# A change to a kernel

A Trainium2 kernel in raw Bass for eight cores. Each change is traced through the code before it is run; then its result is given, and at the end why.

## The inputs

From the reference program:

~~~python
kernel_name = 'mk_metaformer_d1_conv_nhwc512_r4_8652d1'
~~~

The reference program's inputs, by name, type and shape, before any split over the cores:

~~~text
x: float32 [32, 56, 56, 128]
L0_conv_w1: float32 [1, 1, 128, 64]
L0_conv_g1: float32 [64]
L0_conv_b1: float32 [64]
L0_conv_m1: float32 [64]
L0_conv_v1: float32 [64]
L0_conv_w2: float32 [3, 3, 2, 64]
L0_conv_g2: float32 [64]
L0_conv_b2: float32 [64]
L0_conv_m2: float32 [64]
L0_conv_v2: float32 [64]
L0_conv_w3: float32 [1, 1, 64, 128]
L0_conv_g3: float32 [128]
L0_conv_b3: float32 [128]
L0_conv_m3: float32 [128]
L0_conv_v3: float32 [128]
L0_ffn_Wa: float32 [3, 40, 40]
L0_ffn_ba: float32 [3, 40]
L0_ffn_Ws: float32 [3, 40, 40]
L0_ffn_bs: float32 [3, 40]
~~~

## The kernel

This version passes the check below. Parts that the changes do not touch are left out, as marked.

~~~python
from contextlib import ExitStack
import numpy as np
import concourse.bass as bass
from concourse import mybir
F32 = mybir.dt.float32
BF16 = mybir.dt.bfloat16
ALU = mybir.AluOpType
ACT = mybir.ActivationFunctionType
AX_X = mybir.AxisListType.X
P = 128
CORES = 8
BATCH_ALL, HEIGHT, WIDTH, C = 32, 56, 56, 128
BATCH = BATCH_ALL // CORES
CM = 64
HALF = CM // 2
PAIRS = BATCH // 2
NJ, NQ = 7, 8
NPAIR = (NJ + 1) // 2
NK, NO = 4, 2
RING = HEIGHT // (NK * NO)
GROUPS = PAIRS * RING
NT = NJ * P
NH = NT // NO
WPAD = 2
WROW = NJ * NQ * 2
WSLOT = WPAD + WROW
WLEN = RING * NK * WSLOT + 2 * WPAD
WIN_ROWS = (1, 2, 0, 3)
GE = 40
UNITS = 3
U0 = GE + 1
U1 = GE + 2
FW = 32
FB = UNITS * FW
NB = 3
NOUT = 6
YROWS = 32
YSTEP = 11
NIBBLE = 16
BN_EPS = 0.001
LN1_EPS, LN2_EPS = 1e-6, 1e-5
ROUND = float(2 ** 23)
BIG = float(2 ** 100)
F_NIB, F_HI, F_MID, F_LO, F_ONE, F_OFF = 0, 9, 15, 19, 21, 24
BEHIND = 5
ACT_TILES, ACT_FIRST, FIRST = 3, 2, 5
BASE_TILES, LAST_TILES, LAST = 1, 0, 4
LAST_FREE = 3
FIRST_TILES = 4
WARM = 7
KEEP_WARM = 5
STEPS = GROUPS + 12
FILLED, DRAINS, LAST_ROWS, LAST_CONV = 6, 14, 17, 19
N_VAR = 1
N_LN = N_VAR + 4
N_RS = 3
N_FEAT = 17
F_READ = 5
N_PICK = 2
N_POST = 8
K_ID, K_W16, K_IOTA, K_EPS, K_NHALF, K_PART = 0, 128, 176, 192, 206, 207
K_END = K_PART + 3
E_BN = K_END
E_W1 = E_BN + 4 * 4
EARLY = E_W1 + CM
# ... lines 66 to 70 left out
LATE = L_L2 + (2 * NB - 1) * YROWS
def build(nc, x, early, late, out):
    ctx = ExitStack()
    with ctx:
        def sb(name, shape, dt=F32):
            return ctx.enter_context(nc.sbuf_tensor(name, shape, dt))
        def sem(name):
            return ctx.enter_context(nc.semaphore(name))
# ... lines 79 to 86 left out
        l1_sb = late_sb[0:UNITS * U0, L_L1:L_L2].rearrange("p (s n) -> p s n", s=2)
# ... lines 88 to 109 left out
        o_sb = sb("o_sb", [P, RING, NJ, C])
# ... lines 111 to 113 left out
        rs_sb = sb("rs_sb", [P, RING, 4, 2 * NJ])
# ... lines 115 to 131 left out
        h0_sb = sb("h0_sb", [UNITS * U0, 3, 4 * P])
        h1_sb = sb("h1_sb", [UNITS * U1, 5 * P])
        yt_sb = sb("yt_sb", [NB * YROWS, P])
        both = sb("both", [P, 2, NJ, 3, 2])
# ... lines 136 to 141 left out
        pt = ctx.enter_context(nc.psum_tensor("pt", [P, 1024], F32))
        p3 = ctx.enter_context(nc.psum_tensor("p3", [P, 1024], F32))
        p1 = ctx.enter_context(nc.psum_tensor("p1", [P, 512], F32))
        p2 = ctx.enter_context(nc.psum_tensor("p2", [P, 512], F32))
        ph0 = ctx.enter_context(nc.psum_tensor("ph0", [P, 512], F32))
        pm = ctx.enter_context(nc.psum_tensor("pm", [P, 512], F32))
        ph1 = pm
        pyt = p1[0:NB * YROWS, 0:P]
        py = pt[:, NT:NT + NB * YROWS]
        early_loaded = sem("early_loaded")
# ... lines 152 to 165 left out
        rs_steps = sem("rs_steps")
# ... lines 167 to 175 left out
        feat_steps = sem("feat_steps")
# ... lines 177 to 180 left out
        h1_psum = sem("h1_psum")
        h1_ready = sem("h1_ready")
        yt_psum = sem("yt_psum")
        yt_ready = sem("yt_ready")
        y_psum = sem("y_psum")
        base_ready = sem("base_ready")
        base_act_ready = sem("base_act_ready")
        z_act_ready = sem("z_act_ready")
        pick_steps = sem("pick_steps")
        post_steps = sem("post_steps")
        BN3_DIAG = 3
        CONV3_SETUP = BN3_DIAG + 1 + 2 * NO
        N_SETUP = CONV3_SETUP + 9 + UNITS + 2
        N_BN = 5
        N_CLEARED = 7
        BN_SCALE1, BN_SCALE2, BN_SCALE3 = 0, 2, 3
        def at(g, count, stage, *part):
            if 0 <= g < count:
                stage(g, *part)
        def base_tiles(g):
            return LAST_TILES if g >= GROUPS - LAST else BASE_TILES
        def act_tiles(g):
            return ACT_FIRST if 1 <= g < FIRST else ACT_TILES
        def feature_rows(g):
            return (p2 if g >= GROUPS - LAST_FREE else ph0)[0:FB, 0:NB * P // 2].bitcast(BF16)
        def layer0_bank(g, c):
            if c == 2 and g == GROUPS - 1:
                return p3[:, 0:512]
            return p3[:, 512:1024] if c == 1 and g >= GROUPS - LAST_FREE else ph0
        def layer1_rows(g, c):
            if c == 2 and g == GROUPS - 1:
                return p2[0:UNITS * U1, 2 * P:3 * P]
            first, n = ((0, 2 * P), (2 * P, 2 * P), (0, P))[c]
            return ph1[0:UNITS * U1, first:first + n]
        with nc.Block() as block:
            @block.sync
            def _(sp):
                def load(g):
                    pair, v = divmod(g, RING)
                    if g >= RING:
                        sp.wait_ge(x1_steps, 2 * (g - RING + 1))
                    if g == 0:
                        sp.dma_start(x_sb[:, v, 0:FIRST_TILES].rearrange("p j c -> p (j c)"), x[g, :, 0:C * FIRST_TILES]).then_inc(x_begun, 16)
                        sp.dma_start(x_sb[:, v, FIRST_TILES:NJ].rearrange("p j c -> p (j c)"), x[g, :, C * FIRST_TILES:NT]).then_inc(x_loaded[v], 16)
                        return
                    if g == 1:
                        sp.wait_ge(x_begun, 16)
                    elif g < 5:
                        sp.wait_ge(x_loaded[g - 2], 16)
                    if g == 4:
                        sp.dma_start(late_sb[:], late).then_inc(late_loaded, 16)
                    sp.dma_start(x_sb[:, v].rearrange("p j c -> p (j c)"), x[g]).then_inc(x_loaded[v], 16)
                def copy_rows(g):
                    pair, v = divmod(g, RING)
                    sp.wait_ge(win_ready, 2 * g + 2)
                    k = NK * v
                    n = NK - 1 if v == RING - 1 else NK
                    sp.dma_start(win[CM:CM + HALF, :, WSLOT * (k + 1):WSLOT * (k + 1 + n)],
                                 win[HALF:CM, :, WSLOT * k:WSLOT * (k + n)]).then_inc(rows_copied[v], 16)
                    n = 1 if v == 0 else 0
                    sp.dma_start(win[CM + HALF:P, :, WSLOT * (k - 1 + n):WSLOT * (k + NK - 1)],
                                 win[0:HALF, :, WSLOT * (k + n):WSLOT * (k + NK)]).then_inc(rows_copied[v], 16)
                def store(g):
                    pair, v = divmod(g, RING)
                    sp.wait_ge(post_steps, N_POST * (g + 1))
                    sp.dma_start(out[g], o_sb[:, v].rearrange("p j c -> p (j c)")).then_inc(out_stored[v], 16)
                for step in range(STEPS):
                    if step < FILLED:
                        at(step, GROUPS, load)
                        at(step - 4, GROUPS, copy_rows)
                    elif step < DRAINS:
                        at(step, GROUPS, load)
                        at(step - 4, GROUPS, copy_rows)
                        at(step - 11, GROUPS, store)
                    else:
                        at(step - 4, GROUPS, copy_rows)
                        at(step - 11, GROUPS, store)
                for v in range(RING):
                    sp.wait_ge(out_stored[v], 16 * PAIRS)
            @block.tensor
            def _(pe):
                def warm_up(_):
                    for n in range(WARM):
                        nc.tensor.matmul(pm[:].rearrange("p (n c) -> p n c", c=P), ones[:], ones[:, None, :].to_broadcast([P, 4, P]),
                                         start=True, stop=True)
                def keep_warm(_):
                    nc.tensor.matmul(pm[:, 0:2 * P].rearrange("p (n c) -> p n c", c=P), ones[:], ones[:, None, :].to_broadcast([P, 2, P]),
                                     start=True, stop=True)
# ... lines 269 to 271 left out
                def spread_conv3(_):
                    pe.wait_ge(setup_steps, BN3_DIAG)
                    nc.tensor.matmul(p3[:, 0:2 * C], ones[:], diag[:], start=True, stop=True).then_inc(bn3_psum, 1)
                def transpose(g):
                    v = g % RING
                    pe.wait_ge(z_ready, g + 1)
                    pe.wait_ge(z_act_ready, g + 1)
                    if g >= 1:
                        pe.wait_ge(zt_ready, g)
                    shown = g - 8
                    if shown >= 0:
                        pe.wait_ge(pick_steps, N_PICK * shown + 1)
                    for j in range(NJ):
                        last = nc.tensor.transpose(pt[:, P * j:P * j + P], z_sb[:, v, j], ident)
                    last.then_inc(zt_psum, 1)
                def conv1(g):
                    v = g % RING
                    pe.wait_ge(zt_ready, g + 1)
                    if g >= 1:
                        pe.wait_ge(win_ready, 2 * g)
                    shown = min(g - 7, GROUPS - 1)
                    if shown >= 0:
                        pe.wait_ge(yt_ready, shown + 1)
                    for h in range(2):
                        for o in range(NO):
# ... lines 297 to 300 left out
                    last.then_inc(c1_psum, 1)
                def conv2(g, dx):
                    pair, v = divmod(g, RING)
                    if dx == 0:
# ... lines 305 to 323 left out
                def conv3(g):
                    v = g % RING
                    pe.wait_ge(h2_ready, 2 * (g + 1))
                    if g == 0:
                        pe.wait_ge(setup_steps, CONV3_SETUP)
                    if g >= 1:
                        pe.wait_ge(x1_steps, 2 * g - 1)
                    for j in range(NJ):
                        for o in range(NO):
                            last = nc.tensor.matmul(p3[CM * o:CM * o + CM, P * j:P * j + P], h2_sb[:, j, o], w3_sb[:, o],
                                                    start=True, stop=True)
                    last.then_inc(c3_psum, 1)
# ... lines 336 to 348 left out
                def cols(c):
                    return (0, 2 * P) if c < 2 else (2 * P, P)
                def layer0(g, c):
                    v = g % RING
                    if c == 0:
# ... lines 354 to 365 left out
                    last.then_inc(h0_psum, 1)
                def layer1(g, c):
                    if c == 0 and g >= 1:
                        pe.wait_ge(h1_ready, 2 * g)
                    if c == 2 and g < GROUPS - 1:
                        pe.wait_ge(h1_ready, 2 * g + 1)
                    pe.wait_ge(h0_ready, 3 * g + c + 1)
                    lo, n = cols(c)
                    for p in range(2):
                        last = nc.tensor.matmul(layer1_rows(g, c), l1_sb[:, p], h0_sb[:, c, n * p:n * p + n],
                                                start=(p == 0), stop=(p == 1))
                    last.then_inc(h1_psum, 1)
                def layer2(g):
                    v = g % RING
                    pe.wait_ge(h1_ready, 2 * g + 2)
                    if g >= 1:
                        pe.wait_ge(yt_ready, g)
                    newest = min(g + 6, GROUPS - 1)
                    if newest >= 0:
                        pe.wait_ge(win_ready, 2 * (newest + 1))
                    for c, b in ((0, 0), (0, 1), (2, 2), (1, 0), (1, 1)):
                        w = l2_sb[:, 2 * b + (c if b < 2 else 0)]
                        last = nc.tensor.matmul(pyt[YROWS * b:YROWS * (b + 1)], w, h1_sb[:, 2 * P * c + P * (b % 2):2 * P * c + P * (b % 2) + P],
                                                start=(c != 1), stop=(c != 0), skip_group_check=True)
                    last.then_inc(yt_psum, 1)
                def outputs(g):
                    v = g % RING
                    pe.wait_ge(yt_ready, g + 1)
                    if g >= 1:
                        pe.wait_ge(pick_steps, N_PICK * (g - 1) + 1)
                    t = min(g + 7, GROUPS - 1)
                    if t >= 0:
                        pe.wait_ge(zt_ready, t + 1)
                    nc.tensor.transpose(py, yt_sb[:], ident[0:NB * YROWS, 0:NB * YROWS]).then_inc(y_psum, 1)
                for step in range(STEPS):
                    if step < FILLED:
# ... lines 402 to 406 left out
                        at(step - 2, KEEP_WARM, keep_warm)
                        at(step - 2, GROUPS, conv1)
                        at(step - 5, GROUPS, conv3)
                    elif step < LAST_ROWS:
                        if step > FILLED:
                            at(step - 3, GROUPS, conv1)
                        at(step - 5, GROUPS, conv2, 0)
                        at(step - 8, GROUPS, features)
                        at(step - 9, GROUPS, layer1, 2)
                        at(step - 10, GROUPS, outputs)
                        at(step - 5, GROUPS, conv2, 1)
                        at(step - 5, GROUPS, conv2, -1)
                        at(step - 9, GROUPS, layer2)
                        at(step - 8, GROUPS, layer0, 0)
                        at(step - 2, GROUPS, transpose)
                        at(step - 8, GROUPS, layer1, 0)
                        at(step - 8, GROUPS, layer0, 1)
                        at(step - 2, KEEP_WARM, keep_warm)
                        at(step - 5, GROUPS, conv3)
                        at(step - 8, GROUPS, layer0, 2)
                        at(step - 8, GROUPS, layer1, 1)
                    elif step < LAST_CONV + 1:
                        at(step - 8, GROUPS, features)
                        at(step - 3, GROUPS, conv1)
                        at(step - 5, GROUPS, conv2, 0)
                        at(step - 10, GROUPS, outputs)
                        at(step - 9, GROUPS, layer1, 2)
                        at(step - 8, GROUPS, layer0, 0)
                        at(step - 5, GROUPS, conv2, 1)
                        at(step - 2, GROUPS, transpose)
                        at(step - 5, GROUPS, conv2, -1)
                        at(step - 9, GROUPS, layer2)
                        at(step - 8, GROUPS, layer0, 1)
                        at(step - 8, GROUPS, layer1, 0)
                        at(step - 5, GROUPS, conv3)
                        at(step - 8, GROUPS, layer0, 2)
                        at(step - 8, GROUPS, layer1, 1)
                    else:
                        if step == LAST_CONV + 1:
                            at(step - 10, GROUPS, outputs)
                        at(step - 8, GROUPS, features)
                        at(step - 9, GROUPS, layer1, 2)
                        at(step - 8, GROUPS, layer0, 0)
                        at(step - 8, GROUPS, layer0, 1)
                        if step > LAST_CONV + 1:
                            at(step - 8, GROUPS, layer0, 2)
                            at(step - 10, GROUPS, outputs)
                        at(step - 9, GROUPS, layer2)
                        at(step - 8, GROUPS, layer1, 0)
                        if step == LAST_CONV + 1:
                            at(step - 8, GROUPS, layer0, 2)
                        at(step - 8, GROUPS, layer1, 1)
            @block.scalar
            def _(act):
                act.dma_start(early_sb[:], early).then_inc(early_loaded, 16)
                act.wait_ge(warm_ready, 1)
                nc.scalar.activation(warm[:], warm[:], ACT.Sqrt)
                def zt_out(g):
                    v = g % RING
                    act.wait_ge(zt_psum, g + 1)
                    if g >= RING:
                        act.wait_ge(c1_psum, g - RING + 1)
                    nc.scalar.copy(zt_sb[:, v].rearrange("p j t -> p (j t)"), pt[:, 0:NT]).then_inc(zt_ready, 1)
                def win_out(g, h):
                    v = g % RING
                    if h == 0:
                        act.wait_ge(c1_psum, g + 1)
                        if g == 0:
                            act.wait_ge(bn_folded, N_BN)
                            act.wait_ge(rings_cleared, N_CLEARED)
                        if g >= RING - 1:
                            act.wait_ge(c2_psum, g - RING + 2)
                    block = slice(CM * h, CM * h + CM)
                    dst = win[0:CM, h, WSLOT * NK * v:WSLOT * NK * (v + 1)].rearrange("p (k a) -> p k a", a=WSLOT)[:, :, WPAD:]
                    nc.scalar.activation(dst, p1[block, 0:NH].rearrange("p (a k) -> p k a", k=NK), ACT.Relu,
                                         scale=bn_scale[block, BN_SCALE1 + h:BN_SCALE1 + h + 1],
                                         bias=bn_bias[block, BN_SCALE1 + h:BN_SCALE1 + h + 1]).then_inc(win_ready, 1)
                def h2_out(g, o):
                    v = g % RING
                    if o == 0:
                        act.wait_ge(c2_psum, g + 1)
                        if g >= 1:
                            act.wait_ge(c3_psum, g)
                    rows = slice(CM * o, CM * o + CM)
                    nc.scalar.activation(h2_sb[rows, :, o].rearrange("p j (a k) -> p j a k", k=NK),
                                         p2[rows, 0:NH].rearrange("p (k j a) -> p j a k", k=NK, j=NJ), ACT.Relu,
                                         scale=bn_scale[rows, BN_SCALE2:BN_SCALE2 + 1],
                                         bias=bn_bias[rows, BN_SCALE2:BN_SCALE2 + 1]).then_inc(h2_ready, 1)
                def normalise_act(g, part):
                    v = g % RING
                    if part == 0:
                        act.wait_ge(rs_steps, N_RS * (g + 1))
                        if g >= RING:
                            act.wait_ge(x1_steps, 2 * (g - RING + 1))
                    for j in range(1) if part == 0 else range(1, act_tiles(g)):
                        last = nc.scalar.activation(z_sb[:, v, j], x_sb[:, v, j], ACT.Identity,
                                                    scale=rs_sb[:, v, 0, j:j + 1], bias=rs_sb[:, v, 1, j:j + 1])
                    if part == 1:
                        last.then_inc(z_act_ready, 1)
                def base_act(g, part):
                    v = g % RING
                    w = (v + BEHIND) % RING
                    if part == 0 and base_tiles(g) > 0:
                        act.wait_ge(rs_steps, N_RS * (g + BEHIND + 1))
                        act.wait_ge(feat_steps, N_FEAT * g + F_READ)
                    half = (base_tiles(g) + 1) // 2
                    for j in range(half) if part == 0 else range(half, base_tiles(g)):
                        nc.scalar.activation(o_sb[:, v, j], o_sb[:, v, j], ACT.Identity,
                                             scale=rs_sb[:, w, 2, NJ + j:NJ + j + 1],
                                             bias=rs_sb[:, w, 1, NJ + j:NJ + j + 1]).then_inc(base_act_ready, 1)
                def ft_out(g):
                    v = g % RING
                    act.wait_ge(ft_psum, g + 1)
                    if g >= 2:
                        act.wait_ge(h0_psum, 3 * (g - 1))
                    nc.scalar.copy(ft_sb[:, g % 2], feature_rows(g)).then_inc(ft_ready, 1)
                def h0_out(g, c):
                    v = g % RING
                    n = 4 * P if c < 2 else 2 * P
                    act.wait_ge(h0_psum, 3 * g + c + 1)
                    if g >= 1:
                        act.wait_ge(h1_psum, 3 * (g - 1) + c + 1)
                    nc.scalar.activation(h0_sb[:, c, 0:n], layer0_bank(g, c)[0:UNITS * U0, 0:n], ACT.Relu).then_inc(h0_ready, 1)
                def h1_out(g, part):
                    lo, n = ((0, 4 * P), (4 * P, P))[part]
                    act.wait_ge(h1_psum, 3 * g + 2 + part)
                    if g >= 1:
                        act.wait_ge(yt_psum, g)
                    nc.scalar.activation(h1_sb[:, lo:lo + n], layer1_rows(g, 2) if part == 1 else ph1[0:UNITS * U1, 0:n], ACT.Relu).then_inc(h1_ready, 1)
                def yt_out(g):
                    v = g % RING
                    act.wait_ge(yt_psum, g + 1)
                    if g >= 1:
                        act.wait_ge(y_psum, g)
                    nc.scalar.copy(yt_sb[:], pyt).then_inc(yt_ready, 1)
                def roots(n):
                    w = n % RING
                    act.wait_ge(ln_steps, N_LN * n + N_VAR)
                    nc.scalar.activation(std[:], veps[:, w], ACT.Sqrt).then_inc(std_ready, 1)
                for step in range(STEPS):
# ... lines 547 to 552 left out
                        at(step - 2, GROUPS, zt_out)
                        at(step - 5, GROUPS, h2_out, 0)
                        at(step - 5, GROUPS, h2_out, 1)
                    elif step < LAST_ROWS:
                        at(step - 2, GROUPS, normalise_act, 0)
                        at(step - 9, GROUPS, h1_out, 0)
                        at(step - 2, GROUPS, normalise_act, 1)
                        at(step - 8, GROUPS, ft_out)
                        at(step - 3, GROUPS, win_out, 0)
                        at(step - 9, GROUPS, h1_out, 1)
                        at(step - 3, GROUPS, win_out, 1)
                        at(step - 5, GROUPS, h2_out, 0)
                        at(step - 8, GROUPS, h0_out, 0)
                        at(step - 5, GROUPS, h2_out, 1)
                        at(step - 2, GROUPS, zt_out)
                        at(step - 1, GROUPS + BEHIND, roots)
                        at(step - 9, GROUPS, yt_out)
                        at(step - 8, GROUPS, base_act, 0)
                        at(step - 8, GROUPS, base_act, 1)
                        at(step - 8, GROUPS, h0_out, 1)
                        at(step - 8, GROUPS, h0_out, 2)
                    else:
                        at(step - 3, GROUPS, win_out, 0)
                        at(step - 8, GROUPS, base_act, 0)
                        at(step - 8, GROUPS, base_act, 1)
                        at(step - 9, GROUPS, h1_out, 0)
                        at(step - 8, GROUPS, ft_out)
                        at(step - 2, GROUPS, normalise_act, 0)
                        at(step - 2, GROUPS, normalise_act, 1)
                        at(step - 9, GROUPS, h1_out, 1)
                        at(step - 8, GROUPS, h0_out, 0)
                        at(step - 3, GROUPS, win_out, 1)
                        at(step - 5, GROUPS, h2_out, 0)
                        at(step - 5, GROUPS, h2_out, 1)
                        at(step - 2, GROUPS, zt_out)
                        at(step - 1, GROUPS + BEHIND, roots)
                        at(step - 8, GROUPS, h0_out, 1)
                        at(step - 9, GROUPS, yt_out)
                        at(step - 8, GROUPS, h0_out, 2)
            @block.gpsimd
            def _(pool):
                nc.gpsimd.memset(ones[:], 1.0).then_inc(rings_cleared, 1)
# ... lines 595 to 612 left out
                def scales(n):
                    w = n % RING
                    pool.wait_ge(ln_steps, N_LN * (n + 1))
                    nc.gpsimd.tensor_scalar(rs_sb[:, w, 3].rearrange("p (n j) -> p n j", n=2), stats[:, w, :, 0:NJ, 1], -1.0, 1.0,
                                            ALU.mult, ALU.mult).then_inc(rs_steps, 1)
                    nc.gpsimd.tensor_scalar(rs_sb[:, w, 2], rs_sb[:, w, 0], 1.0, 1.0, ALU.mult, ALU.add).then_inc(rs_steps, 1)
                    pool.wait_ge(rs_steps, N_RS * n + 1)
                    nc.gpsimd.tensor_tensor(rs_sb[:, w, 1], rs_sb[:, w, 0], rs_sb[:, w, 3], ALU.mult).then_inc(rs_steps, 1)
                def base_pool(g, part):
                    v = g % RING
                    w = (v + BEHIND) % RING
                    if part == 0:
                        pool.wait_ge(rs_steps, N_RS * (g + BEHIND + 1))
                        pool.wait_ge(feat_steps, N_FEAT * g + F_READ)
                    first = base_tiles(g)
                    half = (first + NJ) // 2
                    for j in range(first, half) if part == 0 else range(half, NJ):
                        last = nc.gpsimd.tensor_scalar(o_sb[:, v, j], o_sb[:, v, j], rs_sb[:, w, 2, NJ + j:NJ + j + 1],
                                                       rs_sb[:, w, 1, NJ + j:NJ + j + 1], ALU.mult, ALU.add)
                    if part == 1:
                        last.then_inc(base_ready, 1)
                def normalise(g):
                    v = g % RING
                    pool.wait_ge(rs_steps, N_RS * (g + 1))
                    if g >= RING:
                        pool.wait_ge(x1_steps, 2 * (g - RING + 1))
                    pool.nop(nofuse=True)
                    for j in range(act_tiles(g), NJ):
                        last = nc.gpsimd.tensor_scalar(z_sb[:, v, j], x_sb[:, v, j], rs_sb[:, v, 0, j:j + 1],
                                                       rs_sb[:, v, 1, j:j + 1], ALU.mult, ALU.add)
                    last.then_inc(z_ready, 1)
# ... lines 644 to 668 left out
            def _(dve):
# ... lines 670 to 672 left out
                def fold_conv3(_):
                    dve.wait_ge(bn_folded, N_BN)
                    nc.vector.tensor_scalar(diag[:, 0:C], ident, bn_scale[:, BN_SCALE3:BN_SCALE3 + 1], None, ALU.mult).then_inc(setup_steps, 1)
                    nc.vector.tensor_scalar(diag[:, C:2 * C], ident, bn_bias[:, BN_SCALE3:BN_SCALE3 + 1], None, ALU.mult).then_inc(setup_steps, 1)
                def split_conv3(_):
                    k = BN3_DIAG
                    dve.wait_ge(late_loaded, 16)
                    dve.wait_ge(rings_cleared, N_CLEARED)
                    dve.wait_ge(bn3_psum, 1)
                    nc.vector.tensor_tensor(w3_sb[:], w3_raw[:, None, :].to_broadcast([P, NO, C]),
                                            p3[:, None, 0:C].to_broadcast([P, NO, C]), ALU.mult).then_inc(setup_steps, 1)
                    dve.wait_ge(setup_steps, k + 1)
                    for o in range(NO):
                        row = CM * (1 - o)
                        nc.vector.tensor_copy(w3_sb[row:row + 1, o], p3[row:row + 1, C:2 * C]).then_inc(setup_steps, 1)
                        nc.vector.memset(h2_sb[row:row + 1, :, o], 1.0).then_inc(setup_steps, 1)
# ... lines 689 to 718 left out
                def pair_of(tiles, i):
                    if 2 * i + 1 < NJ:
                        return tiles[:, 2 * i:2 * i + 2].rearrange("p t c -> p c t")
                    return tiles[:, 2 * i, :, None].to_broadcast([P, C, 2])
                def stats1(g, i):
                    pair, v = divmod(g, RING)
                    if g == 0 and i == 0:
                        dve.wait_ge(x_begun, 16)
                    if i == (FIRST_TILES // 2 if g == 0 else 0):
                        dve.wait_ge(x_loaded[v], 16 * (pair + 1))
                    last = nc.vector.bn_stats(stats[:, v, 0, 2 * i:2 * i + 2].rearrange("p t s -> p (t s)"), pair_of(x_sb[:, v], i))
                    if i == NPAIR - 1:
                        last.then_inc(stats1_taken, 1)
                def stats2(g, i):
                    v = g % RING
                    if i == 0:
                        dve.wait_ge(x1_steps, 2 * (g + 1))
                    last = nc.vector.bn_stats(stats[:, (v + BEHIND) % RING, 1, 2 * i:2 * i + 2].rearrange("p t s -> p (t s)"),
                                              pair_of(o_sb[:, v], i))
                    if i == NPAIR - 1:
                        last.then_inc(stats2_taken, 1)
                def moments(n):
                    w = n % RING
                    if n == 0:
                        dve.wait_ge(early_loaded, 16)
                    dve.wait_ge(stats1_taken, min(n, GROUPS - 1) + 1)
                    if n >= BEHIND:
                        dve.wait_ge(stats2_taken, n - BEHIND + 1)
                    if n >= RING:
                        dve.wait_ge(z_ready, n - RING + 1)
                        dve.wait_ge(z_act_ready, n - RING + 1)
                    nc.vector.scalar_tensor_tensor(veps[:, w].rearrange("p (n j) -> p n j", n=2), stats[:, w, :, 0:NJ, 2], 1.0 / C,
                                                   eps.rearrange("p (n j) -> p n j", n=2), ALU.mult, ALU.add).then_inc(ln_steps, 1)
                def inverse(n, part):
# ... lines 753 to 763 left out
                    else:
                        dve.wait_ge(ln_steps, k + 3)
                        old = n - RING - BEHIND
                        if old >= 0:
                            dve.wait_ge(base_ready, old + 1)
                            dve.wait_ge(base_act_ready, sum(base_tiles(n) for n in range(old + 1)))
                        nc.vector.scalar_tensor_tensor(rs_sb[:, w, 0], near_one[:], 1.5, inv[:], ALU.add, ALU.mult).then_inc(ln_steps, 1)
                def residual(g, part):
                    pair, v = divmod(g, RING)
                    z = z_sb[:, v].rearrange("p j c -> p (j c)")
                    if part == 0:
                        dve.wait_ge(c3_psum, g + 1)
                        nc.vector.tensor_tensor(z, p3[:, 0:NT], z, ALU.add).then_inc(x1_steps, 1)
                    else:
                        dve.wait_ge(x1_steps, 2 * g + 1)
                        if g >= RING:
                            dve.wait_ge(out_stored[v], 16 * pair)
                        nc.vector.scalar_tensor_tensor(o_sb[:, v].rearrange("p j c -> p (j c)"), z, 0.0, x_sb[:, v].rearrange("p j c -> p (j c)"),
                                                       ALU.max, ALU.add).then_inc(x1_steps, 1)
# ... lines 783 to 788 left out
                    def spread(ap, n):
                        return ap[:, :, :, None].to_broadcast([P, NJ, ap.shape[2], n])
                    def each(ap, n):
                        return ap[:, :, None].to_broadcast([P, NJ, n])
# ... lines 793 to 840 left out
                def post(g, part):
# ... lines 842 to 867 left out
                    elif part in (6, 7):
                        n, lo = ((0, 32), (1, 36))[part - 6]
                        dve.wait_ge(post_steps, k + part - 1)
                        if part == 6:
                            dve.wait_ge(base_ready, g + 1)
                            dve.wait_ge(base_act_ready, sum(base_tiles(n) for n in range(g + 1)))
                        o = o_sb[:, v, :, lo:lo + NIBBLE]
                        nc.vector.scalar_tensor_tensor(o, hot[:, :, n], 2.0, o, ALU.mult, ALU.add).then_inc(post_steps, 1)
                    else:
# ... lines 877 to 1028 left out
def _constants():
    k = np.zeros((P, K_END), np.float32)
    k[:, K_ID:K_ID + P] = np.eye(P)
    k[:, K_W16:K_W16 + 48] = np.tile(np.arange(-16, 0), 3)
    k[:, K_IOTA:K_IOTA + 16] = np.arange(1, 17)
    k[:, K_EPS:K_EPS + NJ] = LN1_EPS
    k[:, K_EPS + NJ:K_EPS + 2 * NJ] = LN2_EPS
    k[:, K_NHALF] = -0.5
    for row, part in _feature_parts():
        for t in range(UNITS):
            k[FW * t + row, K_PART + part] = 1.0
    return k
def _feature_parts():
    rows = [(F_NIB + 3 * a + n, n) for a in range(3) for n in range(3)]
    rows += [(F_HI + 3 * a + n, n) for a in range(2) for n in range(3)]
    rows += [(F_MID + 2 * a + n, n) for a in range(2) for n in range(2)]
    rows += [(F_LO + a, 0) for a in range(2)]
    rows += [(F_ONE + n, n) for n in range(3)]
    rows += [(F_OFF + a, 0) for a in range(2)]
    return rows
# ... lines 1049 to 1066 left out
def _place(inputs):
    f = {n.replace("L0_conv_", "").replace("L0_ffn_", ""): np.asarray(a) for n, a in inputs.items()}
    W, bias = (f["Wa"], f["Ws"]), (f["ba"], f["bs"])
    bn = np.zeros((P, 4, 4), np.float32)
    for n, part in enumerate("gbmv"):
        p1, p2, p3 = f[part + "1"], f[part + "2"], f[part + "3"]
        bn[:, n, 0] = np.tile(p1[:HALF], 4)
        bn[:, n, 1] = np.tile(p1[HALF:], 4)
        bn[:, n, 2] = np.tile(p2, 2)
# ... lines 1076 to 1084 left out
    l0 = np.tile(_layer0(W, bias).transpose(2, 0, 1, 3), (UNITS, 1, 1, 1))
# ... lines 1086 to 1092 left out
        def head(t, m, row, which):
            l2[t, :GE, m, row] = W[p][2][which]
            l2[t, GE + p, m, row] = bias[p][2][which]
        last = GE - 1
# ... lines 1097 to 1109 left out
    for first, part in ((0, _constants()), (E_BN, bn), (E_W1, f["w1"].reshape(C, CM))):
        early[:, first:first + part.size // P] = part.reshape(P, -1)
    w3 = np.tile(f["w3"].reshape(CM, C), (NO, 1))
    for first, rows, part in ((L_V2, P, v2), (L_W3, P, w3), (L_L0, FB, l0), (L_L1, UNITS * U0, l1), (L_L2, UNITS * U1, l2)):
        late[:rows, first:first + part.size // rows] = part.reshape(rows, -1)
    return {"early": early, "late": late}
IMAGE_DIMS = (PAIRS, 2, RING, NK, NO, NJ, NQ, C)
GROUP_ORDER = (0, 2, 4, 6, 1, 3, 5, 7)
def _to_groups(images):
    return np.ascontiguousarray(images.reshape(IMAGE_DIMS).transpose(GROUP_ORDER)).reshape(GROUPS, P, NT)
def _from_groups(groups):
    dims = [IMAGE_DIMS[d] for d in GROUP_ORDER]
    return groups.reshape(dims).transpose(np.argsort(GROUP_ORDER)).reshape(BATCH, HEIGHT, WIDTH, C)
def kernel(**inputs):
    import concourse.bacc as bacc
    from concourse.bass_utils import run_bass_kernel_spmd as run
    nc = bacc.Bacc("TRN2", target_bir_lowering=False, num_devices=CORES)
    weights = {f"{n}_dram": a for n, a in _place({n: a for n, a in inputs.items() if n != "x"}).items()}
    x = np.asarray(inputs["x"]).reshape(CORES, BATCH, HEIGHT, WIDTH, C)
    per_core = [{"x_dram": _to_groups(x[core]), **weights} for core in range(CORES)]
    args = [nc.dram_tensor(n, a.shape, mybir.dt.from_np(a.dtype), kind="ExternalInput").ap() for n, a in per_core[0].items()]
    args.append(nc.dram_tensor("out_dram", (GROUPS, P, NT), F32, kind="ExternalOutput").ap())
    build(nc, *args)
    results = run(nc, per_core, core_ids=list(range(CORES))).results
    return np.concatenate([_from_groups(r["out_dram"]) for r in results], axis=0)
~~~

## The check

Each version is built for the chip and then run in the instruction-level simulator with its race detector on. The run must end, and the outputs must be finite and agree with the reference within bounds. A version can fail by a data race, a semaphore race, a deadlock, NaN or inf, wrong values, a read of memory that it has not written, or a refusal by the build. The simulator fills memory that was never written with NaN and refuses most reads of bytes that still belong to an earlier tile. The race detector takes semaphore waits and drains, with what follows from them, as order. Queue order serves between TensorE's matmuls and transposes, except in the row-tile case below; on another engine it does not order a compute instruction's write after an earlier compute instruction's read, whatever the distance. It also counts as data races, when nothing orders them, two engines on one PSUM bank and 32-partition quadrant, reads included; two matmuls from different row tiles of one tiling mode into one bank and quadrant; and two Pool instructions in which different Q7 cores both read or both write the same 16 partitions, the cores being counted from each operand's start partition. A wait on an engine's compute instruction covers its earlier compute instructions. Most reads of SBUF or PSUM bytes last written under another tensor's name are refused, padding included.

## Change 1, to the kernel above

~~~diff
--- before.py
+++ after.py
@@ -34,6 +34,7 @@
 FB = UNITS * FW
 NB = 3
 NOUT = 6
+H1_COL = (0, 3 * P, 2 * P)
 YROWS = 32
 YSTEP = 11
 NIBBLE = 16
@@ -44,13 +45,12 @@
 F_NIB, F_HI, F_MID, F_LO, F_ONE, F_OFF = 0, 9, 15, 19, 21, 24
 BEHIND = 5
 ACT_TILES, ACT_FIRST, FIRST = 3, 2, 5
-BASE_TILES, LAST_TILES, LAST = 1, 0, 4
 LAST_FREE = 3
 FIRST_TILES = 4
 WARM = 7
 KEEP_WARM = 5
 STEPS = GROUPS + 12
-FILLED, DRAINS, LAST_ROWS, LAST_CONV = 6, 14, 17, 19
+FILLED, DRAINS, LAST_CONV = 6, 14, 19
 N_VAR = 1
 N_LN = N_VAR + 4
 N_RS = 3
@@ -145,7 +145,6 @@
         p2 = ctx.enter_context(nc.psum_tensor("p2", [P, 512], F32))
         ph0 = ctx.enter_context(nc.psum_tensor("ph0", [P, 512], F32))
         pm = ctx.enter_context(nc.psum_tensor("pm", [P, 512], F32))
-        ph1 = pm
         pyt = p1[0:NB * YROWS, 0:P]
         py = pt[:, NT:NT + NB * YROWS]
         early_loaded = sem("early_loaded")
@@ -184,7 +183,6 @@
         yt_ready = sem("yt_ready")
         y_psum = sem("y_psum")
         base_ready = sem("base_ready")
-        base_act_ready = sem("base_act_ready")
         z_act_ready = sem("z_act_ready")
         pick_steps = sem("pick_steps")
         post_steps = sem("post_steps")
@@ -197,8 +195,6 @@
         def at(g, count, stage, *part):
             if 0 <= g < count:
                 stage(g, *part)
-        def base_tiles(g):
-            return LAST_TILES if g >= GROUPS - LAST else BASE_TILES
         def act_tiles(g):
             return ACT_FIRST if 1 <= g < FIRST else ACT_TILES
         def feature_rows(g):
@@ -207,11 +203,9 @@
             if c == 2 and g == GROUPS - 1:
                 return p3[:, 0:512]
             return p3[:, 512:1024] if c == 1 and g >= GROUPS - LAST_FREE else ph0
-        def layer1_rows(g, c):
-            if c == 2 and g == GROUPS - 1:
-                return p2[0:UNITS * U1, 2 * P:3 * P]
-            first, n = ((0, 2 * P), (2 * P, 2 * P), (0, P))[c]
-            return ph1[0:UNITS * U1, first:first + n]
+        def layer1_rows(c):
+            bank, first, n = ((p1, 0, 2 * P), (pm, 2 * P, 2 * P), (pm, P, P))[c]
+            return bank[0:UNITS * U1, first:first + n]
         with nc.Block() as block:
             @block.sync
             def _(sp):
@@ -289,6 +283,8 @@
                     pe.wait_ge(zt_ready, g + 1)
                     if g >= 1:
                         pe.wait_ge(win_ready, 2 * g)
+                    if g >= 6:
+                        pe.wait_ge(h1_ready, 2 * (g - 6) + 1)
                     shown = min(g - 7, GROUPS - 1)
                     if shown >= 0:
                         pe.wait_ge(yt_ready, shown + 1)
@@ -366,13 +362,15 @@
                     last.then_inc(h0_psum, 1)
                 def layer1(g, c):
                     if c == 0 and g >= 1:
+                        pe.wait_ge(yt_ready, g)
+                    if c == 1 and g >= 1:
                         pe.wait_ge(h1_ready, 2 * g)
-                    if c == 2 and g < GROUPS - 1:
+                    if c == 2:
                         pe.wait_ge(h1_ready, 2 * g + 1)
                     pe.wait_ge(h0_ready, 3 * g + c + 1)
                     lo, n = cols(c)
                     for p in range(2):
-                        last = nc.tensor.matmul(layer1_rows(g, c), l1_sb[:, p], h0_sb[:, c, n * p:n * p + n],
+                        last = nc.tensor.matmul(layer1_rows(c), l1_sb[:, p], h0_sb[:, c, n * p:n * p + n],
                                                 start=(p == 0), stop=(p == 1))
                     last.then_inc(h1_psum, 1)
                 def layer2(g):
@@ -385,7 +383,7 @@
                         pe.wait_ge(win_ready, 2 * (newest + 1))
                     for c, b in ((0, 0), (0, 1), (2, 2), (1, 0), (1, 1)):
                         w = l2_sb[:, 2 * b + (c if b < 2 else 0)]
-                        last = nc.tensor.matmul(pyt[YROWS * b:YROWS * (b + 1)], w, h1_sb[:, 2 * P * c + P * (b % 2):2 * P * c + P * (b % 2) + P],
+                        last = nc.tensor.matmul(pyt[YROWS * b:YROWS * (b + 1)], w, h1_sb[:, H1_COL[c] + P * (b % 2):H1_COL[c] + P * (b % 2) + P],
                                                 start=(c != 1), stop=(c != 0), skip_group_check=True)
                     last.then_inc(yt_psum, 1)
                 def outputs(g):
@@ -407,55 +405,37 @@
                         at(step - 2, KEEP_WARM, keep_warm)
                         at(step - 2, GROUPS, conv1)
                         at(step - 5, GROUPS, conv3)
-                    elif step < LAST_ROWS:
+                    elif step < LAST_CONV:
                         if step > FILLED:
                             at(step - 3, GROUPS, conv1)
                         at(step - 5, GROUPS, conv2, 0)
-                        at(step - 8, GROUPS, features)
-                        at(step - 9, GROUPS, layer1, 2)
-                        at(step - 10, GROUPS, outputs)
                         at(step - 5, GROUPS, conv2, 1)
                         at(step - 5, GROUPS, conv2, -1)
                         at(step - 9, GROUPS, layer2)
+                        at(step - 8, GROUPS, features)
+                        at(step - 2, GROUPS, transpose)
                         at(step - 8, GROUPS, layer0, 0)
-                        at(step - 2, GROUPS, transpose)
-                        at(step - 8, GROUPS, layer1, 0)
-                        at(step - 8, GROUPS, layer0, 1)
                         at(step - 2, KEEP_WARM, keep_warm)
                         at(step - 5, GROUPS, conv3)
+                        at(step - 9, GROUPS, outputs)
+                        at(step - 8, GROUPS, layer0, 1)
+                        at(step - 8, GROUPS, layer1, 0)
                         at(step - 8, GROUPS, layer0, 2)
                         at(step - 8, GROUPS, layer1, 1)
-                    elif step < LAST_CONV + 1:
+                        at(step - 8, GROUPS, layer1, 2)
+                    else:
+                        at(step - 9, GROUPS, layer2)
                         at(step - 8, GROUPS, features)
-                        at(step - 3, GROUPS, conv1)
-                        at(step - 5, GROUPS, conv2, 0)
-                        at(step - 10, GROUPS, outputs)
-                        at(step - 9, GROUPS, layer1, 2)
-                        at(step - 8, GROUPS, layer0, 0)
-                        at(step - 5, GROUPS, conv2, 1)
-                        at(step - 2, GROUPS, transpose)
-                        at(step - 5, GROUPS, conv2, -1)
-                        at(step - 9, GROUPS, layer2)
-                        at(step - 8, GROUPS, layer0, 1)
-                        at(step - 8, GROUPS, layer1, 0)
-                        at(step - 5, GROUPS, conv3)
-                        at(step - 8, GROUPS, layer0, 2)
-                        at(step - 8, GROUPS, layer1, 1)
-                    else:
-                        if step == LAST_CONV + 1:
-                            at(step - 10, GROUPS, outputs)
-                        at(step - 8, GROUPS, features)
-                        at(step - 9, GROUPS, layer1, 2)
                         at(step - 8, GROUPS, layer0, 0)
                         at(step - 8, GROUPS, layer0, 1)
-                        if step > LAST_CONV + 1:
+                        if step == GROUPS + 7:
                             at(step - 8, GROUPS, layer0, 2)
-                            at(step - 10, GROUPS, outputs)
-                        at(step - 9, GROUPS, layer2)
                         at(step - 8, GROUPS, layer1, 0)
-                        if step == LAST_CONV + 1:
+                        if step < GROUPS + 7:
                             at(step - 8, GROUPS, layer0, 2)
                         at(step - 8, GROUPS, layer1, 1)
+                        at(step - 8, GROUPS, layer1, 2)
+                        at(step - 9, GROUPS, outputs)
             @block.scalar
             def _(act):
                 act.dma_start(early_sb[:], early).then_inc(early_loaded, 16)
@@ -482,7 +462,6 @@
                                          scale=bn_scale[block, BN_SCALE1 + h:BN_SCALE1 + h + 1],
                                          bias=bn_bias[block, BN_SCALE1 + h:BN_SCALE1 + h + 1]).then_inc(win_ready, 1)
                 def h2_out(g, o):
-                    v = g % RING
                     if o == 0:
                         act.wait_ge(c2_psum, g + 1)
                         if g >= 1:
@@ -498,22 +477,11 @@
                         act.wait_ge(rs_steps, N_RS * (g + 1))
                         if g >= RING:
                             act.wait_ge(x1_steps, 2 * (g - RING + 1))
-                    for j in range(1) if part == 0 else range(1, act_tiles(g)):
+                    for j in range(act_tiles(g) - 1) if part == 0 else range(act_tiles(g) - 1, act_tiles(g)):
                         last = nc.scalar.activation(z_sb[:, v, j], x_sb[:, v, j], ACT.Identity,
                                                     scale=rs_sb[:, v, 0, j:j + 1], bias=rs_sb[:, v, 1, j:j + 1])
                     if part == 1:
                         last.then_inc(z_act_ready, 1)
-                def base_act(g, part):
-                    v = g % RING
-                    w = (v + BEHIND) % RING
-                    if part == 0 and base_tiles(g) > 0:
-                        act.wait_ge(rs_steps, N_RS * (g + BEHIND + 1))
-                        act.wait_ge(feat_steps, N_FEAT * g + F_READ)
-                    half = (base_tiles(g) + 1) // 2
-                    for j in range(half) if part == 0 else range(half, base_tiles(g)):
-                        nc.scalar.activation(o_sb[:, v, j], o_sb[:, v, j], ACT.Identity,
-                                             scale=rs_sb[:, w, 2, NJ + j:NJ + j + 1],
-                                             bias=rs_sb[:, w, 1, NJ + j:NJ + j + 1]).then_inc(base_act_ready, 1)
                 def ft_out(g):
                     v = g % RING
                     act.wait_ge(ft_psum, g + 1)
@@ -528,11 +496,11 @@
                         act.wait_ge(h1_psum, 3 * (g - 1) + c + 1)
                     nc.scalar.activation(h0_sb[:, c, 0:n], layer0_bank(g, c)[0:UNITS * U0, 0:n], ACT.Relu).then_inc(h0_ready, 1)
                 def h1_out(g, part):
-                    lo, n = ((0, 4 * P), (4 * P, P))[part]
-                    act.wait_ge(h1_psum, 3 * g + 2 + part)
+                    lo, n, first = ((0, 2 * P, 0), (2 * P, 3 * P, P))[part]
+                    act.wait_ge(h1_psum, 3 * g + (1, 3)[part])
                     if g >= 1:
                         act.wait_ge(yt_psum, g)
-                    nc.scalar.activation(h1_sb[:, lo:lo + n], layer1_rows(g, 2) if part == 1 else ph1[0:UNITS * U1, 0:n], ACT.Relu).then_inc(h1_ready, 1)
+                    nc.scalar.activation(h1_sb[:, lo:lo + n], (p1, pm)[part][0:UNITS * U1, first:first + n], ACT.Relu).then_inc(h1_ready, 1)
                 def yt_out(g):
                     v = g % RING
                     act.wait_ge(yt_psum, g + 1)
@@ -553,42 +521,36 @@
                         at(step - 2, GROUPS, zt_out)
                         at(step - 5, GROUPS, h2_out, 0)
                         at(step - 5, GROUPS, h2_out, 1)
-                    elif step < LAST_ROWS:
-                        at(step - 2, GROUPS, normalise_act, 0)
-                        at(step - 9, GROUPS, h1_out, 0)
+                    elif step < LAST_CONV:
+                        if step == FILLED:
+                            at(step - 2, GROUPS, normalise_act, 0)
+                        at(step - 3, GROUPS, win_out, 0)
+                        at(step - 3, GROUPS, win_out, 1)
                         at(step - 2, GROUPS, normalise_act, 1)
+                        at(step - 5, GROUPS, h2_out, 0)
                         at(step - 8, GROUPS, ft_out)
-                        at(step - 3, GROUPS, win_out, 0)
-                        at(step - 9, GROUPS, h1_out, 1)
-                        at(step - 3, GROUPS, win_out, 1)
-                        at(step - 5, GROUPS, h2_out, 0)
+                        at(step - 5, GROUPS, h2_out, 1)
                         at(step - 8, GROUPS, h0_out, 0)
-                        at(step - 5, GROUPS, h2_out, 1)
                         at(step - 2, GROUPS, zt_out)
-                        at(step - 1, GROUPS + BEHIND, roots)
                         at(step - 9, GROUPS, yt_out)
-                        at(step - 8, GROUPS, base_act, 0)
-                        at(step - 8, GROUPS, base_act, 1)
-                        at(step - 8, GROUPS, h0_out, 1)
-                        at(step - 8, GROUPS, h0_out, 2)
-                    else:
-                        at(step - 3, GROUPS, win_out, 0)
-                        at(step - 8, GROUPS, base_act, 0)
-                        at(step - 8, GROUPS, base_act, 1)
-                        at(step - 9, GROUPS, h1_out, 0)
-                        at(step - 8, GROUPS, ft_out)
-                        at(step - 2, GROUPS, normalise_act, 0)
-                        at(step - 2, GROUPS, normalise_act, 1)
-                        at(step - 9, GROUPS, h1_out, 1)
-                        at(step - 8, GROUPS, h0_out, 0)
-                        at(step - 3, GROUPS, win_out, 1)
-                        at(step - 5, GROUPS, h2_out, 0)
-                        at(step - 5, GROUPS, h2_out, 1)
-                        at(step - 2, GROUPS, zt_out)
                         at(step - 1, GROUPS + BEHIND, roots)
                         at(step - 8, GROUPS, h0_out, 1)
+                        at(step - 8, GROUPS, h1_out, 0)
+                        at(step - 8, GROUPS, h0_out, 2)
+                        at(step - 1, GROUPS, normalise_act, 0)
+                        at(step - 8, GROUPS, h1_out, 1)
+                    else:
                         at(step - 9, GROUPS, yt_out)
-                        at(step - 8, GROUPS, h0_out, 2)
+                        at(step - 8, GROUPS, ft_out)
+                        at(step - 8, GROUPS, h0_out, 0)
+                        at(step - 8, GROUPS, h0_out, 1)
+                        at(step - 1, GROUPS + BEHIND, roots)
+                        if step == GROUPS + 7:
+                            at(step - 8, GROUPS, h0_out, 2)
+                        at(step - 8, GROUPS, h1_out, 0)
+                        if step < GROUPS + 7:
+                            at(step - 8, GROUPS, h0_out, 2)
+                        at(step - 8, GROUPS, h1_out, 1)
             @block.gpsimd
             def _(pool):
                 nc.gpsimd.memset(ones[:], 1.0).then_inc(rings_cleared, 1)
@@ -624,9 +586,8 @@
                     if part == 0:
                         pool.wait_ge(rs_steps, N_RS * (g + BEHIND + 1))
                         pool.wait_ge(feat_steps, N_FEAT * g + F_READ)
-                    first = base_tiles(g)
-                    half = (first + NJ) // 2
-                    for j in range(first, half) if part == 0 else range(half, NJ):
+                    half = NJ // 2
+                    for j in range(half) if part == 0 else range(half, NJ):
                         last = nc.gpsimd.tensor_scalar(o_sb[:, v, j], o_sb[:, v, j], rs_sb[:, w, 2, NJ + j:NJ + j + 1],
                                                        rs_sb[:, w, 1, NJ + j:NJ + j + 1], ALU.mult, ALU.add)
                     if part == 1:
@@ -766,7 +727,6 @@
                         old = n - RING - BEHIND
                         if old >= 0:
                             dve.wait_ge(base_ready, old + 1)
-                            dve.wait_ge(base_act_ready, sum(base_tiles(n) for n in range(old + 1)))
                         nc.vector.scalar_tensor_tensor(rs_sb[:, w, 0], near_one[:], 1.5, inv[:], ALU.add, ALU.mult).then_inc(ln_steps, 1)
                 def residual(g, part):
                     pair, v = divmod(g, RING)
@@ -870,7 +830,6 @@
                         dve.wait_ge(post_steps, k + part - 1)
                         if part == 6:
                             dve.wait_ge(base_ready, g + 1)
-                            dve.wait_ge(base_act_ready, sum(base_tiles(n) for n in range(g + 1)))
                         o = o_sb[:, v, :, lo:lo + NIBBLE]
                         nc.vector.scalar_tensor_tensor(o, hot[:, :, n], 2.0, o, ALU.mult, ALU.add).then_inc(post_steps, 1)
                     else:
~~~

### Trace

1. The diff, hunk by hunk.
 - `H1_COL` is added: column starts 0, 384, 256 in `h1_sb`.
 - `BASE_TILES`, `LAST_TILES`, `LAST`, `LAST_ROWS`, `ph1`, `base_act_ready`, `base_tiles`, `base_act` go, with two DVE waits on `base_act_ready`.
 - `layer1_rows(c)`: c=0 to p1[0:256], c=1 to pm[256:512], c=2 to pm[128:256].
 - `conv1` gains a wait on `h1_ready`; `layer1` has its waits changed.
 - `layer2` reads `h1_sb` through `H1_COL`.
 - The PE and ACT step lists are reordered: `outputs` moves to step-9, `layer1(…,2)` and both `h1_out` to step-8, `normalise_act` part 0 to step-1.
 - `normalise_act` splits its tiles differently; `h1_out` reads p1, then pm[128:512]; Pool's base takes all seven tiles.

2. Sizes. BATCH=4, PAIRS=2, RING=7, GROUPS=14, STEPS=26, GROUPS+7=21. `layer2(13)` and `outputs(13)` fall at step 22; `features(13)`, `layer0(13)`, `layer1(13)` at 21; `conv1(13)` at 16; `conv3(13)` at 18, the last step of `step < LAST_CONV`; `roots(18)` at 19, listed in the else branch. No group is lost from the printed lists.

3. Layout. `h1_out` part 0 copies p1[0:256] to h1 0:256. Part 1 copies pm[128:512] to h1 256:640: c=2 (pm 128:256) lands at 256:384, c=1 (pm 256:512) at 384:640. `H1_COL[1]`=384 with b=0,1 reads 384:512 and 512:640; `H1_COL[2]`=256, b=2, reads 256:384. The tensor has 5·128=640 columns and 126 partitions. Values and written ranges match.

4. p1 is now shared by conv1, layer1 c=0 and `pyt`. At step 8, `conv1(5)` fills p1 and `win_out(5)` reads it; `layer2(-1)` does not run, so does anything hold `layer1(0,0)` back? It waits `h0_ready` ≥ 1, produced by `h0_out(0,0)`, which ACT issues after both `win_out(5)` in step 8. A wait on an engine's compute instruction covers its earlier compute instructions, so that read is ordered.
 At step 9, `layer2(0)` waits `win_ready` ≥ 2·7=14, which is `win_out(6)`, the last conv1. In general newest = s-3.

5. The other edges on p1. `yt_out(g-1)` reads `pyt`; `layer1(g,0)` waits `yt_ready` ≥ g, exactly that. `h1_out(g,0)` reads p1; the next PE write is `conv1(g+6)` in the next step, waiting `h1_ready` ≥ 2g+1. For conv1(6) at step 9 that is 1, which is `h1_out(0,0)`. After conv1 ends, the next writer is `layer2(g)`, waiting `h1_ready` ≥ 2g+2. Between, PE writes ph0, p3, pm or pt. The bank × quadrant rule of the Trainium skill's PSUM page is therefore met for p1.

6. pm. `layer1(g,1)` waits `h1_ready` ≥ 2g, so `h1_out(g-1,1)` has left the bank. `layer1(g,2)` follows on PE, and ACT reads pm only after `h1_psum` ≥ 3g+3. Could c=2's `start` spoil c=1? The PSUM page says `first_mm` clears bits over the bank, not data; c=1's two matmuls are already issued and nothing accumulates there later. `keep_warm` writes pm[0:256], last at step 6, before `layer1(0,1)` at step 8. Clean.

7. has_written in p1: `layer1(g,0)` issues p=0 and p=1 back to back. `layer2` issues its five matmuls with nothing between; c=0 starts quadrants 0 and 1, c=1 adds to them, b=2 has its own quadrant. Accumulation is intact.

8. pt and py share a bank. `outputs(s-9)` comes after `transpose(s-2)` and waits `zt_ready` ≥ t+1 with t=min(g+7,13)=s-2 while transposes run: exactly that transpose's read. `transpose(8)` at step 10 waits `pick_steps` ≥ 1 for group 0, and the latest outputs before it is `outputs(0)` of step 9. `outputs(g)` also waits the pick of g-1. Old and new positions both agree with these constants.

9. ph0. `features(g)` follows `layer1(g-1,2)`, which waits `h0_ready` ≥ 3g, so ph0's last reader is done. Does `layer0(g,1)`, now before `layer1(g,0)`, hold for `h0_out(g,0)`? Its waits are partly left out. The old list at steps 17 and 18 (g=9,10, still ph0) also issued it before `layer1(g,0)`, with no printed wait between that covers `h0_out(g,0)`; the function is untouched. The same inference serves c=2 against c=1.

10. Cycles within a middle step s. ACT: `win_out` needs conv1 (first on PE); `normalise_act` part 1; `h2_out` needs conv2; `ft_out` needs features; `h0_out(0)`; `zt_out` needs the transpose; `yt_out` needs layer2; `roots`; `h0_out(1)`; `h1_out(0)`; `h0_out(2)`; part 0 of the next group; `h1_out(1)`. PE's `layer2` needs `win_out(s-3)`, early on ACT. `outputs` needs `yt_out`, which needs only layer2 and the previous outputs. `layer1(…,2)` needs `h1_out(…,0)`, which needs `layer1(…,0)`. No printed edge points backward.
 Step 21: `layer0(13,2)` and `h0_out(13,2)` both precede `layer1(13,0)` and `h1_out(13,0)`; the lists agree.

11. Early part 0. `normalise_act(s-1,0)` waits `rs_steps` ≥ 3s, needing `roots(s-1)`, placed before it on ACT. Can the DVE or Pool side need something behind it? `moments(s-1)` needs `stats2(s-6)`, hence `conv3(s-6)` of the previous step. Pool's and DVE's step lists are left out, but formerly this same part preceded both `h1_out` of group s-8, so the scales could not depend on them; `conv3` and `outputs` now come no later than before. For g ≥ 7, `x1_steps` ≥ 2(g-6) frees the z slot. Step 6 runs part 0 for groups 4 and 5, step 7 part 1 for 5; `act_tiles` 2 or 3 splits without gap or repeat.

12. Base work. Pool takes tiles 0–2, then 3–6, after its `rs_steps` and `feat_steps` waits, and `base_ready` covers all seven. `post` part 6 and `inverse` (row 0 of `rs_sb`) wait on it, so nothing is left for the dropped semaphore. Whether an omitted line still names a removed symbol cannot be seen.

13. `h1_sb` reuse: `h1_out(g,·)` waits `yt_psum` ≥ g, so `layer2(g-1)` has read. `h0_sb[c]` waits `h1_psum` ≥ 3(g-1)+c+1, and layer1 still issues c=0,1,2, so the counts mean what they say.

14. Weighing: no fault was met. The riskiest new access is layer1 c=0 writing p1 among conv1 and `pyt`, closed by `pe.wait_ge(h1_ready, 2 * (g - 6) + 1)` in conv1 and the `yt_ready` wait in layer1. The remaining doubt lies in omitted waits and step lists. The forecast is a pass.

Verdict before the run: it passes the check (chance of passing: 87 in 100).

### Result

The version passed the check.

## Why change 1 passed

A near version failed with a data race:

~~~text
PsumBankConflict: PSUM bank conflict (core 0): Activation READ(pm) and the earlier PE WRITE(pm) both use PSUM bank 7, partitions 0-31, and nothing orders them: the earlier instruction is PE instruction #203 and engine Activation is only synchronized with PE instructions through #199.
Prior Instruction I-422 :  PE Matmult out=[dt.float32@pm_set+256:[[512, 126], [1, 256]]] in=[dt.float32@h0_sb_set+768:[[1536, 123], [1, 256]], dt.float32@late_sb_set+802:[[1088, 123], [1, 126]]] start_tensor_calc=False stop_tensor_calc=True tile_size=(128, 128) tile_position=(0, 0)  update:S[h1_psum]++1
[cut]
~~~

From that version to this one:

~~~diff
--- before.py
+++ after.py
@@ -146,5 +146,4 @@
         ph0 = ctx.enter_context(nc.psum_tensor("ph0", [P, 512], F32))
         pm = ctx.enter_context(nc.psum_tensor("pm", [P, 512], F32))
-        ph1 = pm
         pyt = p1[0:NB * YROWS, 0:P]
         py = pt[:, NT:NT + NB * YROWS]
@@ -206,6 +205,6 @@
             return p3[:, 512:1024] if c == 1 and g >= GROUPS - LAST_FREE else ph0
         def layer1_rows(c):
-            first, n = ((0, 2 * P), (2 * P, 2 * P), (P, P))[c]
-            return ph1[0:UNITS * U1, first:first + n]
+            bank, first, n = ((p1, 0, 2 * P), (pm, 2 * P, 2 * P), (pm, P, P))[c]
+            return bank[0:UNITS * U1, first:first + n]
         with nc.Block() as block:
             @block.sync
@@ -285,4 +284,6 @@
                     if g >= 1:
                         pe.wait_ge(win_ready, 2 * g)
+                    if g >= 6:
+                        pe.wait_ge(h1_ready, 2 * (g - 6) + 1)
                     shown = min(g - 7, GROUPS - 1)
                     if shown >= 0:
@@ -362,4 +363,6 @@
                 def layer1(g, c):
                     if c == 0 and g >= 1:
+                        pe.wait_ge(yt_ready, g)
+                    if c == 1 and g >= 1:
                         pe.wait_ge(h1_ready, 2 * g)
                     if c == 2:
@@ -498,5 +501,5 @@
                     if g >= 1:
                         act.wait_ge(yt_psum, g)
-                    nc.scalar.activation(h1_sb[:, lo:lo + n], ph1[0:UNITS * U1, first:first + n], ACT.Relu).then_inc(h1_ready, 1)
+                    nc.scalar.activation(h1_sb[:, lo:lo + n], (p1, pm)[part][0:UNITS * U1, first:first + n], ACT.Relu).then_inc(h1_ready, 1)
                 def yt_out(g):
                     v = g % RING
~~~

The easiest place to break is the early `h1_out` part 0. It now waits only for `h1_psum` ≥ 3g+1, which is layer1's c=0, while PE may go on to c=1. In the near version `layer1_rows` put all three parts in `ph1`, that is in `pm`. Its failing pair is an Activation read of `pm` and I-422, a PE write. I-422 writes `pm_set+256` from `h0_sb_set+768` with stop set, so it is the second matmul of layer1's c=1. Activation was synchronized only through #199, short of #203. The cut message does not print the read's operand, but of the printed Activation stages only `h1_out` reads `pm`, and its part 1 waits for 3g+3, which lies past I-422, so the read is part 0. Disjoint columns do not help: the message names bank 7, partitions 0-31, and the PSUM page of the Trainium skill also counts bank and quadrant.

Here `((p1, 0, 2 * P), (pm, 2 * P, 2 * P), (pm, P, P))[c]` sends c=0 to `p1`, and `(p1, pm)[part]` makes part 0 read there. Part 1 reads `pm` after 3g+3, when all three parts are done. The borrowed bank is guarded by `pe.wait_ge(h1_ready, 2 * (g - 6) + 1)` in `conv1` and `pe.wait_ge(yt_ready, g)` before c=0. The c=1 wait on `h1_ready` 2g keeps the next write of `pm` behind part 1's read.

The trace in hindsight. The forecast was right. Steps 5 and 6 decided it: `p1` is guarded on both sides, and `pm` is read only after count 3g+3. Step 5 is false in one detail: "Between, PE writes ph0, p3, pm or pt". After `conv1` ends, `conv2(12)` at step 17 and `conv2(13)` at step 18 also come before `layer2`; their output is in `p2`, as `h2_out` shows. That is not `p1`, so the conclusion stands. Step 9 (layer0's reuse of ph0), step 11 (Pool and DVE order) and step 12 (removed names) rested partly on left-out lines. The pass settles these doubts for the check only; on a chip the version is not run.

To carry over. When an engine's wait is loosened so that it reads one part of a PSUM bank early, check whether TensorE may still be writing another part of that bank and quadrant. If the early part moves to another bank, check each earlier reader and next writer there.
